# LSTM recurrence moved from fp32 matmuls to a split-fp16 scheme, with power-of-two scaling of weights and state and a new per-step gate reduction

A Trainium2 kernel in raw Bass, reviewed for correctness before it was run.

## The reference

~~~python
import numpy as np
import jax
import jax.numpy as jnp
def _softmax(x, axis=-1):
    return jax.nn.softmax(x, axis=axis)
def _gelu(x):
    return jax.nn.gelu(x, approximate=True)
def _silu(x):
    return jax.nn.silu(x)
def _sigmoid(x):
    return jax.nn.sigmoid(x)
def _layernorm(x, axis=-1, eps=1e-05):
    m = jnp.mean(x, axis=axis, keepdims=True)
    v = jnp.var(x, axis=axis, keepdims=True)
    return (x - m) / jnp.sqrt(v + eps)
def _scatter_add(tgt, idx, src, axis=0):
    return tgt.at[idx].add(src)
def _segment_sum(src, seg, n):
    return jax.ops.segment_sum(src, seg, n)
kernel_name = 'mk_cond_resid_d1_seqx_r4_c7ddbc'
def setup_inputs(seed: int=0):
    np.random.seed(seed)
    _w = jnp.asarray
    def _rec_inputs():
        import jax
        import jax.numpy as jnp
        _rk = jax.random.key(seed)
        x = -0.000125 + 0.9999 * jax.random.normal(jax.random.fold_in(_rk, 1), (2, 1024, 256), jnp.float32)
        _lenS = 1024 - jax.random.randint(jax.random.fold_in(_rk, 7), (2,), 0, max(1, 1024 // 4) + 1, jnp.int32)
        _lenS2 = 1024 - jax.random.randint(jax.random.fold_in(_rk, 8), (2,), 0, max(1, 1024 // 4) + 1, jnp.int32)
        cond_1024 = -0.00493535 + 1.00056 * jax.random.normal(jax.random.fold_in(_rk, 11), (2, 256), jnp.float32)
        return (x, cond_1024)
    x, cond_1024 = _rec_inputs()
    def _L0_cond_setup():
        import jax, jax.numpy as jnp
        import numpy as np
        N, T, D, H = (64, 128, 256, 256)
        def lstm_scan(x, h0, Wx, Wh, b):
            xW = jnp.einsum('ntd,dg->ntg', x, Wx) + b
            Hdim = h0.shape[1]
            c0 = jnp.zeros_like(h0)
            def step(carry, xw_t):
                prev_h, prev_c = carry
                a = xw_t + prev_h @ Wh
                i = jax.nn.sigmoid(a[:, :Hdim])
                f = jax.nn.sigmoid(a[:, Hdim:2 * Hdim])
                o = jax.nn.sigmoid(a[:, 2 * Hdim:3 * Hdim])
                g = jnp.tanh(a[:, 3 * Hdim:])
                next_c = f * prev_c + i * g
                next_h = o * jnp.tanh(next_c)
                return ((next_h, next_c), next_h)
            _, hs = jax.lax.scan(step, (h0, c0), jnp.swapaxes(xW, 0, 1))
            return jnp.swapaxes(hs, 0, 1)
        key = jax.random.key(seed)
        k1, k2, k3, k4 = jax.random.split(key, 4)
        x = jax.random.normal(k1, (N, T, D), dtype=jnp.float32)
        h0 = jax.random.normal(k2, (N, H), dtype=jnp.float32)
        Wx = jax.random.normal(k3, (D, 4 * H), dtype=jnp.float32) / np.sqrt(D)
        Wh = jax.random.normal(k4, (H, 4 * H), dtype=jnp.float32) / np.sqrt(H)
        b = jnp.zeros((4 * H,), dtype=jnp.float32)
        return {'x': x, 'h0': h0, 'Wx': Wx, 'Wh': Wh, 'b': b}
    _L0_cond_all = _L0_cond_setup()
    _L0_cond_in = {k: v for k, v in _L0_cond_all.items() if k in ('Wx', 'Wh', 'b')}
    del _L0_cond_all
    return {'x': x, 'cond_1024': cond_1024, 'L0_cond_Wx': _L0_cond_in['Wx'], 'L0_cond_Wh': _L0_cond_in['Wh'], 'L0_cond_b': _L0_cond_in['b']}
def reference(x, cond_1024, L0_cond_Wx, L0_cond_Wh, L0_cond_b):
    import jax
    import jax.numpy as jnp
    def _L0_cond_ref(x, h0, Wx, Wh, b):
        import jax, jax.numpy as jnp
        import numpy as np
        N, T, D, H = (64, 128, 256, 256)
        def lstm_scan(x, h0, Wx, Wh, b):
            xW = jnp.einsum('ntd,dg->ntg', x, Wx) + b
            Hdim = h0.shape[1]
            c0 = jnp.zeros_like(h0)
            def step(carry, xw_t):
                prev_h, prev_c = carry
                a = xw_t + prev_h @ Wh
                i = jax.nn.sigmoid(a[:, :Hdim])
                f = jax.nn.sigmoid(a[:, Hdim:2 * Hdim])
                o = jax.nn.sigmoid(a[:, 2 * Hdim:3 * Hdim])
                g = jnp.tanh(a[:, 3 * Hdim:])
                next_c = f * prev_c + i * g
                next_h = o * jnp.tanh(next_c)
                return ((next_h, next_c), next_h)
            _, hs = jax.lax.scan(step, (h0, c0), jnp.swapaxes(xW, 0, 1))
            return jnp.swapaxes(hs, 0, 1)
        return lstm_scan(x, h0, Wx, Wh, b)
    x = x + _L0_cond_ref(x, cond_1024, L0_cond_Wx, L0_cond_Wh, L0_cond_b)
    return x
_drawn_inputs = setup_inputs
def setup_inputs(seed=0):
    import zlib
    import numpy as np
    out = dict(_drawn_inputs(seed))
    spreads = {'L0_cond_b': (0.0, 0.1)}
    factors = {}
    for name, (base, spread) in spreads.items():
        noise = np.random.default_rng([zlib.crc32(name.encode()), seed]).standard_normal(out[name].shape)
        drawn = base * np.exp(spread * noise) if base else spread * noise
        out[name] = jnp.asarray(drawn.astype(out[name].dtype))
    for name, factor in factors.items():
        out[name] = (out[name] * factor).astype(out[name].dtype)
    return out
~~~

## The kernel before

This version passed the check below.

~~~python
from contextlib import ExitStack
import concourse.bass as bass
from concourse import mybir
F32 = mybir.dt.float32
ALU = mybir.AluOpType
ACT = mybir.ActivationFunctionType
P = 128
U = 8
GATES = [2, 0, 1, 3]
O, I, F, G = range(4)
def lstm_residual(nc, x_t, h0_t, w_x, w_h, bias, out_t):
    D, T, B = x_t.shape
    H = h0_t.shape[0]
    KD, M = D // P, H // P
    S = M * B
    A = 4 * S
    TB = 512 // B
    NB = T // TB
    with ExitStack() as ctx:
        def sb(name, shape):
            return ctx.enter_context(nc.sbuf_tensor(name, shape, F32))
        def sem(name):
            return ctx.enter_context(nc.semaphore(name))
        x_sb = sb("x_sb", [P, KD, T, B])
        wx_sb = sb("wx_sb", [P, KD, 4 * H])
        wh_sb = sb("wh_sb", [P, M, 4 * H])
        bias_sb = sb("bias_sb", [P, 4 * M])
        xw_sb = sb("xw_sb", [P, T, 4, M, B])
        ident = sb("ident", [P, P])
        h_ring = sb("h_ring", [P, U, M, B])
        acts = sb("acts", [P, 2, 5, S])
        prods = sb("prods", [P, 2, 2, S])
        tanh_c = sb("tanh_c", [P, 2, S])
        out_sb = sb("out_sb", [P, M, T, B])
        gate_ps = [ctx.enter_context(nc.psum_tensor(f"gate_ps{i}", [P, 512], F32)) for i in range(2)]
        xw_ps = [ctx.enter_context(nc.psum_tensor(f"xw_ps{i}", [P, 512], F32)) for i in range(4)]
        x_in = sem("x_in")
        wx_in = sem("wx_in")
        wh_in = sem("wh_in")
        h0_in = sem("h0_in")
        ident_made = sem("ident_made")
        wh_scaled = sem("wh_scaled")
        h0_doubled = sem("h0_doubled")
        c0_cleared = sem("c0_cleared")
        xw_done = sem("xw_done")
        xw_copied = sem("xw_copied")
        gates_done = sem("gates_done")
        acts_done = sem("acts_done")
        prods_done = sem("prods_done")
        c_done = sem("c_done")
        tanh_c_done = sem("tanh_c_done")
        h_done = sem("h_done")
        out_done = sem("out_done")
        out_stored = sem("out_stored")
        block = ctx.enter_context(nc.Block())
        @block.sync
        def _(sp):
            sp.dma_start(wx_sb[:], w_x.rearrange("(k p) n -> p k n", p=P)).then_inc(wx_in, 16)
            sp.dma_start(bias_sb[:], bias).then_inc(wx_in, 16)
            sp.dma_start(x_sb[:], x_t.rearrange("(k p) t b -> p k t b", p=P)).then_inc(x_in, 16)
            sp.dma_start(wh_sb[:], w_h.rearrange("(k p) n -> p k n", p=P)).then_inc(wh_in, 16)
            sp.dma_start(h_ring[:, U - 1], h0_t.rearrange("(m p) b -> p m b", p=P)).then_inc(h0_in, 16)
            out_v = out_t.rearrange("(m p) t b -> p m t b", p=P)
            for n in range(4):
                sp.wait_ge(out_done, T // U // 4 * (n + 1))
                ts = slice(T // 4 * n, T // 4 * (n + 1))
                sp.dma_start(out_v[:, :, ts], out_sb[:, :, ts]).then_inc(out_stored, 16)
            sp.wait_ge(out_stored, 64)
        @block.gpsimd
        def _(pool):
            pool.memset(ident[:], 0.0).then_inc(ident_made, 1)
            pool.wait_ge(ident_made, 1)
            pool.affine_select(out=ident[:], in_=ident[:], compare_op=ALU.not_equal, fill=1.0, base=0,
                               pattern=[[-1, P]], channel_multiplier=1).then_inc(ident_made, 1)
        @block.tensor
        def _(pe):
            pe.wait_ge(wx_in, 32)
            pe.wait_ge(x_in, 16)
            for n in range(NB):
                for c in range(4 * M):
                    q = n * 4 * M + c
                    if q >= 4:
                        pe.wait_ge(xw_copied, q - 3)
                    g, m = GATES[c // M], c % M
                    for k in range(KD):
                        mm = pe.matmul(xw_ps[q % 4][:, :], wx_sb[:, k, g * H + m * P:g * H + (m + 1) * P],
                                       x_sb[:, k, n * TB:(n + 1) * TB, :],
                                       start=(k == 0), stop=(k == KD - 1))
                    mm.then_inc(xw_done, 1)
            pe.wait_ge(ident_made, 2)
            pe.wait_ge(wh_scaled, 2)
            pe.wait_ge(xw_copied, NB * 4 * M)
            pe.wait_ge(h0_doubled, 1)
            with pe.Fori(0, T // U) as r:
                for u in range(U):
                    ps = gate_ps[u % 2]
                    pe.matmul(ps[:, 0:A], ident[:], xw_sb[:, bass.ds(r * U + u, 1)], start=True, stop=False,
                              skip_group_check=True)
                    pe.wait_ge(h_done, r * U + u)
                    for c in range(4 * M):
                        g, m = GATES[c // M], c % M
                        for k in range(M):
                            mm = pe.matmul(ps[:, B * c:B * c + B],
                                           wh_sb[:, k, g * H + m * P:g * H + (m + 1) * P],
                                           h_ring[:, (u - 1) % U, k, :], start=False,
                                           stop=(c == 4 * M - 1 and k == M - 1), skip_group_check=True)
                    mm.then_inc(gates_done, 1)
        @block.scalar
        def _(act):
            with act.Fori(0, T // U) as r:
                for u in range(U):
                    p = u % 2
                    act.wait_ge(gates_done, r * U + u + 1)
                    act.activation(acts[:, p, 0:4, :], gate_ps[p][:, 0:A], ACT.Tanh).then_inc(acts_done, 1)
                    act.wait_ge(c_done, r * U + u + 1)
                    act.activation(tanh_c[:, p, :], acts[:, 1 - p, 4, :], ACT.Tanh, scale=0.5)\
                        .then_inc(tanh_c_done, 1)
        @block.vector
        def _(dve):
            dve.memset(acts[:, 0, 4, :], 0.0).then_inc(c0_cleared, 1)
            for n in range(NB):
                for c in range(4 * M):
                    q = n * 4 * M + c
                    g, m = c // M, c % M
                    dve.wait_ge(xw_done, q + 1)
                    j = GATES[g] * M + m
                    dve.tensor_scalar(xw_sb[:, n * TB:(n + 1) * TB, g, m, :], xw_ps[q % 4][:, :]
                                      .rearrange("p (t b) -> p t b", b=B), bias_sb[:, j:j + 1],
                                      1.0 if g == G else 0.5, ALU.add, ALU.mult).then_inc(xw_copied, 1)
            dve.wait_ge(wh_in, 16)
            dve.tensor_scalar(wh_sb[:, :, 0:3 * H], wh_sb[:, :, 0:3 * H], 0.25, None, ALU.mult)\
               .then_inc(wh_scaled, 1)
            dve.tensor_scalar(wh_sb[:, :, 3 * H:], wh_sb[:, :, 3 * H:], 0.5, None, ALU.mult)\
               .then_inc(wh_scaled, 1)
            dve.wait_ge(h0_in, 16)
            dve.tensor_scalar(h_ring[:, U - 1], h_ring[:, U - 1], 2.0, None, ALU.mult).then_inc(h0_doubled, 1)
            dve.wait_ge(c0_cleared, 1)
            with dve.Fori(0, T // U) as r:
                for u in range(U):
                    p = u % 2
                    dve.wait_ge(acts_done, r * U + u + 1)
                    dve.scalar_tensor_tensor(out=prods[:, p], in0=acts[:, p, I:F + 1], scalar=1.0,
                                             in1=acts[:, p, G:G + 2], op0=ALU.add, op1=ALU.mult)\
                       .then_inc(prods_done, 1)
                    dve.wait_ge(prods_done, r * U + u + 1)
                    dve.scalar_tensor_tensor(out=acts[:, 1 - p, 4], in0=prods[:, p, 1], scalar=0.5,
                                             in1=prods[:, p, 0], op0=ALU.mult, op1=ALU.add)\
                       .then_inc(c_done, 1)
                    dve.wait_ge(tanh_c_done, r * U + u + 1)
                    dve.scalar_tensor_tensor(out=h_ring[:, u].rearrange("p m b -> p (m b)"),
                                             in0=acts[:, p, O], scalar=1.0, in1=tanh_c[:, p],
                                             op0=ALU.add, op1=ALU.mult).then_inc(h_done, 1)
                dve.wait_ge(h_done, r * U + U)
                for m in range(M):
                    ins = dve.scalar_tensor_tensor(out=out_sb[:, m, bass.ds(r * U, U)], in0=h_ring[:, :, m, :],
                                                   scalar=0.5, in1=x_sb[:, m, bass.ds(r * U, U)],
                                                   op0=ALU.mult, op1=ALU.add)
                ins.then_inc(out_done, 1)
def kernel(**inputs):
    import numpy as np
    import concourse.bacc as bacc
    from concourse.bass_utils import run_bass_kernel_spmd
    x = np.asarray(inputs["x"])
    arrays = {
        "x_t": np.ascontiguousarray(x.transpose(2, 1, 0)),
        "h0_t": np.ascontiguousarray(np.asarray(inputs["cond_1024"]).T),
        "w_x": np.ascontiguousarray(inputs["L0_cond_Wx"]),
        "w_h": np.ascontiguousarray(inputs["L0_cond_Wh"]),
        "bias": np.ascontiguousarray(np.asarray(inputs["L0_cond_b"]).reshape(-1, P).T),
    }
    nc = bacc.Bacc("TRN2", target_bir_lowering=False, num_devices=1)
    args = [nc.dram_tensor(n, a.shape, F32, kind="ExternalInput").ap() for n, a in arrays.items()]
    out = nc.dram_tensor("out_t", arrays["x_t"].shape, F32, kind="ExternalOutput").ap()
    lstm_residual(nc, *args, out)
    r = run_bass_kernel_spmd(nc, [arrays], core_ids=[0])
    return np.ascontiguousarray(r.results[0]["out_t"].transpose(2, 1, 0))
~~~

## The change

The recurrent product is rebuilt from fp16 matmuls: `wh` and `h` are each scaled by powers of two and split into a high and a low fp16 part. Three partial products, w_lo·h_hi, w_hi·h_hi and w_hi·h_lo, stand in for one fp32 product. The weight scale comes at run time from the largest absolute weight, and the Tanh activation's `scale=unscale` undoes it. The low part of `h` gets its own PSUM columns, so one matmul per weight tile serves both halves of `h`, and a VectorE reduction adds the two column sets. Step 0 uses the unsplit fp32 `wh_sb` and `h0_sb`, and step t+1's input term is issued before `h` of step t is ready.

~~~diff
--- before.py
+++ after.py
@@ -1,35 +1,54 @@
 from contextlib import ExitStack
 import concourse.bass as bass
 from concourse import mybir
 F32 = mybir.dt.float32
+F16 = mybir.dt.float16
+I32 = mybir.dt.int32
 ALU = mybir.AluOpType
 ACT = mybir.ActivationFunctionType
+AX = mybir.AxisListType
+RMAX = bass.bass_isa.ReduceOp.max
 P = 128
 U = 8
 GATES = [2, 0, 1, 3]
 O, I, F, G = range(4)
+H_BITS = 14
+W_TOP = 14
+LEAST = 2.0 ** -46
 def lstm_residual(nc, x_t, h0_t, w_x, w_h, bias, out_t):
     D, T, B = x_t.shape
     H = h0_t.shape[0]
     KD, M = D // P, H // P
     S = M * B
-    A = 4 * S
+    C = 4 * M
     TB = 512 // B
     NB = T // TB
     with ExitStack() as ctx:
-        def sb(name, shape):
-            return ctx.enter_context(nc.sbuf_tensor(name, shape, F32))
+        def sb(name, shape, dt=F32):
+            return ctx.enter_context(nc.sbuf_tensor(name, shape, dt))
         def sem(name):
             return ctx.enter_context(nc.semaphore(name))
         x_sb = sb("x_sb", [P, KD, T, B])
         wx_sb = sb("wx_sb", [P, KD, 4 * H])
         wh_sb = sb("wh_sb", [P, M, 4 * H])
-        bias_sb = sb("bias_sb", [P, 4 * M])
-        xw_sb = sb("xw_sb", [P, T, 4, M, B])
+        w_hi = sb("w_hi", [P, M, 4 * H], F16)
+        w_lo = sb("w_lo", [P, M, 4 * H], F16)
+        w_scaled = sb("w_scaled", [P, M, 4 * H])
+        bias_sb = sb("bias_sb", [P, C])
+        w_max = sb("w_max", [P, 1])
+        w_top = sb("w_top", [P, 1])
+        scale_w = sb("scale_w", [P, 1])
+        scale_a = sb("scale_a", [P, 2])
+        unscale = sb("unscale", [P, 1])
+        xw_sb = sb("xw_sb", [P, T, C, B])
         ident = sb("ident", [P, P])
+        h0_sb = sb("h0_sb", [P, M, B])
+        h_parts = sb("h_parts", [P, 2, M, 2, B], F16)
         h_ring = sb("h_ring", [P, U, M, B])
+        sums = sb("sums", [P, 2, C * B])
         acts = sb("acts", [P, 2, 5, S])
+        o_gate = sb("o_gate", [P, 2, S])
         prods = sb("prods", [P, 2, 2, S])
         tanh_c = sb("tanh_c", [P, 2, S])
         out_sb = sb("out_sb", [P, M, T, B])
         gate_ps = [ctx.enter_context(nc.psum_tensor(f"gate_ps{i}", [P, 512], F32)) for i in range(2)]
@@ -38,29 +57,35 @@
         wx_in = sem("wx_in")
         wh_in = sem("wh_in")
         h0_in = sem("h0_in")
         ident_made = sem("ident_made")
-        wh_scaled = sem("wh_scaled")
-        h0_doubled = sem("h0_doubled")
-        c0_cleared = sem("c0_cleared")
+        w_max_done = sem("w_max_done")
+        w_top_done = sem("w_top_done")
+        scales_done = sem("scales_done")
+        w_cut = sem("w_cut")
+        h0_scaled = sem("h0_scaled")
         xw_done = sem("xw_done")
         xw_copied = sem("xw_copied")
         gates_done = sem("gates_done")
+        sums_done = sem("sums_done")
         acts_done = sem("acts_done")
         prods_done = sem("prods_done")
         c_done = sem("c_done")
+        o_done = sem("o_done")
         tanh_c_done = sem("tanh_c_done")
+        h_hi_done = sem("h_hi_done")
         h_done = sem("h_done")
+        h_lo_done = sem("h_lo_done")
         out_done = sem("out_done")
         out_stored = sem("out_stored")
         block = ctx.enter_context(nc.Block())
         @block.sync
         def _(sp):
+            sp.dma_start(wh_sb[:], w_h.rearrange("(k p) n -> p k n", p=P)).then_inc(wh_in, 16)
             sp.dma_start(wx_sb[:], w_x.rearrange("(k p) n -> p k n", p=P)).then_inc(wx_in, 16)
             sp.dma_start(bias_sb[:], bias).then_inc(wx_in, 16)
             sp.dma_start(x_sb[:], x_t.rearrange("(k p) t b -> p k t b", p=P)).then_inc(x_in, 16)
-            sp.dma_start(wh_sb[:], w_h.rearrange("(k p) n -> p k n", p=P)).then_inc(wh_in, 16)
-            sp.dma_start(h_ring[:, U - 1], h0_t.rearrange("(m p) b -> p m b", p=P)).then_inc(h0_in, 16)
+            sp.dma_start(h0_sb[:], h0_t.rearrange("(m p) b -> p m b", p=P)).then_inc(h0_in, 16)
             out_v = out_t.rearrange("(m p) t b -> p m t b", p=P)
             for n in range(4):
                 sp.wait_ge(out_done, T // U // 4 * (n + 1))
                 ts = slice(T // 4 * n, T // 4 * (n + 1))
@@ -71,90 +96,150 @@
             pool.memset(ident[:], 0.0).then_inc(ident_made, 1)
             pool.wait_ge(ident_made, 1)
             pool.affine_select(out=ident[:], in_=ident[:], compare_op=ALU.not_equal, fill=1.0, base=0,
                                pattern=[[-1, P]], channel_multiplier=1).then_inc(ident_made, 1)
+            pool.wait_ge(w_max_done, 1)
+            pool.partition_all_reduce(w_top[:], w_max[:], P, RMAX).then_inc(w_top_done, 1)
+        def w_tile(w, c, k):
+            at = GATES[c // M] * H + c % M * P
+            return w[:, k, at:at + P]
         @block.tensor
         def _(pe):
             pe.wait_ge(wx_in, 32)
             pe.wait_ge(x_in, 16)
             for n in range(NB):
-                for c in range(4 * M):
-                    q = n * 4 * M + c
+                for c in range(C):
+                    q = n * C + c
                     if q >= 4:
                         pe.wait_ge(xw_copied, q - 3)
-                    g, m = GATES[c // M], c % M
                     for k in range(KD):
-                        mm = pe.matmul(xw_ps[q % 4][:, :], wx_sb[:, k, g * H + m * P:g * H + (m + 1) * P],
+                        mm = pe.matmul(xw_ps[q % 4][:, :], w_tile(wx_sb, c, k),
                                        x_sb[:, k, n * TB:(n + 1) * TB, :],
                                        start=(k == 0), stop=(k == KD - 1))
                     mm.then_inc(xw_done, 1)
+            def step_ps(p):
+                return gate_ps[p][:, 0:C * 2 * B].rearrange("p (c s b) -> p c s b", c=C, s=2)
+            def put_inputs(p, t):
+                pe.matmul(step_ps(p)[:, :, 0, :], ident[:], xw_sb[:, t], start=True, stop=False,
+                          skip_group_check=True)
+            def product(p):
+                h = h_parts[:, 1 - p]
+                for c in range(C):
+                    for k in range(M):
+                        pe.matmul(step_ps(p)[:, c, 0, :], w_tile(w_lo, c, k), h[:, k, 0, :],
+                                  start=False, stop=False, skip_group_check=True)
+                yield
+                for c in range(C):
+                    for k in range(M):
+                        mm = pe.matmul(step_ps(p)[:, c], w_tile(w_hi, c, k), h[:, k],
+                                       start=False, stop=(c == C - 1 and k == M - 1), skip_group_check=True)
+                mm.then_inc(gates_done, 1)
+            def steps(r, n):
+                for u in range(n):
+                    p = (u + 1) % 2
+                    put_inputs(p, bass.ds(r * U + u + 1, 1))
+                    halves = product(p)
+                    pe.wait_ge(h_hi_done, r * U + u + 1)
+                    next(halves)
+                    pe.wait_ge(h_lo_done, r * U + u + 1)
+                    next(halves, None)
             pe.wait_ge(ident_made, 2)
-            pe.wait_ge(wh_scaled, 2)
-            pe.wait_ge(xw_copied, NB * 4 * M)
-            pe.wait_ge(h0_doubled, 1)
-            with pe.Fori(0, T // U) as r:
-                for u in range(U):
-                    ps = gate_ps[u % 2]
-                    pe.matmul(ps[:, 0:A], ident[:], xw_sb[:, bass.ds(r * U + u, 1)], start=True, stop=False,
-                              skip_group_check=True)
-                    pe.wait_ge(h_done, r * U + u)
-                    for c in range(4 * M):
-                        g, m = GATES[c // M], c % M
-                        for k in range(M):
-                            mm = pe.matmul(ps[:, B * c:B * c + B],
-                                           wh_sb[:, k, g * H + m * P:g * H + (m + 1) * P],
-                                           h_ring[:, (u - 1) % U, k, :], start=False,
-                                           stop=(c == 4 * M - 1 and k == M - 1), skip_group_check=True)
-                    mm.then_inc(gates_done, 1)
+            pe.wait_ge(xw_copied, NB * C)
+            pe.wait_ge(h0_scaled, 1)
+            put_inputs(0, slice(0, 1))
+            for c in range(C):
+                for k in range(M):
+                    mm = pe.matmul(step_ps(0)[:, c, 0, :], w_tile(wh_sb, c, k), h0_sb[:, k, :],
+                                   start=False, stop=True, skip_group_check=True)
+            mm.then_inc(gates_done, 1)
+            pe.wait_ge(w_cut, 2)
+            with pe.Fori(0, T // U - 1) as r:
+                steps(r, U)
+            steps(T // U - 1, U - 1)
         @block.scalar
         def _(act):
+            act.wait_ge(scales_done, 4)
             with act.Fori(0, T // U) as r:
                 for u in range(U):
                     p = u % 2
-                    act.wait_ge(gates_done, r * U + u + 1)
-                    act.activation(acts[:, p, 0:4, :], gate_ps[p][:, 0:A], ACT.Tanh).then_inc(acts_done, 1)
+                    act.wait_ge(sums_done, r * U + u + 1)
+                    act.activation(acts[:, p, 0:4, :], sums[:, p], ACT.Tanh, scale=unscale[:, 0:1])\
+                        .then_inc(acts_done, 1)
                     act.wait_ge(c_done, r * U + u + 1)
                     act.activation(tanh_c[:, p, :], acts[:, 1 - p, 4, :], ACT.Tanh, scale=0.5)\
                         .then_inc(tanh_c_done, 1)
         @block.vector
         def _(dve):
-            dve.memset(acts[:, 0, 4, :], 0.0).then_inc(c0_cleared, 1)
+            dve.wait_ge(wh_in, 16)
+            dve.tensor_reduce(w_max[:], wh_sb[:], AX.XY, ALU.max, apply_absolute_value=True)\
+               .then_inc(w_max_done, 1)
+            dve.memset(acts[:, 0, 4, :], 0.0)
+            dve.wait_ge(w_top_done, 1)
+            top_bits = w_top[:].bitcast(I32)
+            dve.tensor_scalar(top_bits, top_bits, 0x7F800000, None, ALU.bitwise_and).then_inc(w_top_done, 1)
+            dve.wait_ge(w_top_done, 2)
+            dve.tensor_scalar(w_top[:], w_top[:], LEAST, None, ALU.max).then_inc(w_top_done, 1)
+            dve.wait_ge(w_top_done, 3)
+            dve.tensor_scalar(scale_w[:].bitcast(I32), top_bits, -1.0, float((254 + W_TOP) << 23),
+                              ALU.mult, ALU.add).then_inc(scales_done, 1)
+            dve.tensor_scalar(unscale[:], w_top[:], 2.0 ** -(W_TOP + H_BITS), None, ALU.mult)\
+               .then_inc(scales_done, 1)
+            dve.wait_ge(scales_done, 2)
+            dve.tensor_scalar(scale_a[:, 0:1], scale_w[:], 2.0 ** (H_BITS - 1), None, ALU.mult)\
+               .then_inc(scales_done, 1)
+            dve.tensor_scalar(scale_a[:, 1:2], scale_w[:], 2.0 ** H_BITS, None, ALU.mult)\
+               .then_inc(scales_done, 1)
+            dve.wait_ge(scales_done, 4)
             for n in range(NB):
-                for c in range(4 * M):
-                    q = n * 4 * M + c
-                    g, m = c // M, c % M
+                for c in range(C):
+                    q = n * C + c
                     dve.wait_ge(xw_done, q + 1)
-                    j = GATES[g] * M + m
-                    dve.tensor_scalar(xw_sb[:, n * TB:(n + 1) * TB, g, m, :], xw_ps[q % 4][:, :]
-                                      .rearrange("p (t b) -> p t b", b=B), bias_sb[:, j:j + 1],
-                                      1.0 if g == G else 0.5, ALU.add, ALU.mult).then_inc(xw_copied, 1)
-            dve.wait_ge(wh_in, 16)
-            dve.tensor_scalar(wh_sb[:, :, 0:3 * H], wh_sb[:, :, 0:3 * H], 0.25, None, ALU.mult)\
-               .then_inc(wh_scaled, 1)
-            dve.tensor_scalar(wh_sb[:, :, 3 * H:], wh_sb[:, :, 3 * H:], 0.5, None, ALU.mult)\
-               .then_inc(wh_scaled, 1)
+                    j = GATES[c // M] * M + c % M
+                    g = int(c // M == G)
+                    dve.tensor_scalar(xw_sb[:, n * TB:(n + 1) * TB, c, :],
+                                      xw_ps[q % 4][:, :].rearrange("p (t b) -> p t b", b=B),
+                                      bias_sb[:, j:j + 1], scale_a[:, g:g + 1], ALU.add, ALU.mult)\
+                       .then_inc(xw_copied, 1)
+            dve.tensor_scalar(wh_sb[:, :, 0:3 * H], wh_sb[:, :, 0:3 * H], 0.5, None, ALU.mult)\
+               .then_inc(w_cut, 1)
             dve.wait_ge(h0_in, 16)
-            dve.tensor_scalar(h_ring[:, U - 1], h_ring[:, U - 1], 2.0, None, ALU.mult).then_inc(h0_doubled, 1)
-            dve.wait_ge(c0_cleared, 1)
+            dve.tensor_scalar(h0_sb[:], h0_sb[:], scale_a[:, 1:2], None, ALU.mult)\
+               .then_inc(h0_scaled, 1)
+            dve.wait_ge(w_cut, 1)
+            dve.tensor_scalar(w_scaled[:], wh_sb[:], scale_w[:, 0:1], None, ALU.mult)
+            dve.tensor_scalar(w_hi[:], wh_sb[:], scale_w[:, 0:1], None, ALU.mult).then_inc(w_cut, 1)
+            dve.wait_ge(w_cut, 2)
+            dve.tensor_tensor(w_lo[:], w_scaled[:], w_hi[:], ALU.subtract).then_inc(w_cut, 1)
             with dve.Fori(0, T // U) as r:
                 for u in range(U):
                     p = u % 2
+                    dve.wait_ge(gates_done, r * U + u + 1)
+                    dve.tensor_reduce(sums[:, p].rearrange("p (c b) -> p c b", b=B),
+                                      gate_ps[p][:, 0:C * 2 * B]
+                                      .rearrange("p (c s b) -> p c b s", c=C, s=2), AX.X, ALU.add)\
+                       .then_inc(sums_done, 1)
                     dve.wait_ge(acts_done, r * U + u + 1)
                     dve.scalar_tensor_tensor(out=prods[:, p], in0=acts[:, p, I:F + 1], scalar=1.0,
                                              in1=acts[:, p, G:G + 2], op0=ALU.add, op1=ALU.mult)\
                        .then_inc(prods_done, 1)
                     dve.wait_ge(prods_done, r * U + u + 1)
                     dve.scalar_tensor_tensor(out=acts[:, 1 - p, 4], in0=prods[:, p, 1], scalar=0.5,
                                              in1=prods[:, p, 0], op0=ALU.mult, op1=ALU.add)\
                        .then_inc(c_done, 1)
+                    dve.tensor_scalar(o_gate[:, p], acts[:, p, O], 1.0, 2.0 ** (H_BITS - 1),
+                                      ALU.add, ALU.mult).then_inc(o_done, 1)
+                    dve.wait_ge(o_done, r * U + u + 1)
                     dve.wait_ge(tanh_c_done, r * U + u + 1)
-                    dve.scalar_tensor_tensor(out=h_ring[:, u].rearrange("p m b -> p (m b)"),
-                                             in0=acts[:, p, O], scalar=1.0, in1=tanh_c[:, p],
-                                             op0=ALU.add, op1=ALU.mult).then_inc(h_done, 1)
-                dve.wait_ge(h_done, r * U + U)
+                    o, tc = (a[:, p].rearrange("p (m b) -> p m b", b=B) for a in (o_gate, tanh_c))
+                    dve.tensor_tensor(h_parts[:, p, :, 0, :], o, tc, ALU.mult).then_inc(h_hi_done, 1)
+                    dve.tensor_tensor(h_ring[:, u], o, tc, ALU.mult).then_inc(h_done, 1)
+                    dve.wait_ge(h_done, r * U + u + 1)
+                    dve.wait_ge(h_hi_done, r * U + u + 1)
+                    dve.tensor_tensor(h_parts[:, p, :, 1, :], h_ring[:, u], h_parts[:, p, :, 0, :],
+                                      ALU.subtract).then_inc(h_lo_done, 1)
                 for m in range(M):
                     ins = dve.scalar_tensor_tensor(out=out_sb[:, m, bass.ds(r * U, U)], in0=h_ring[:, :, m, :],
-                                                   scalar=0.5, in1=x_sb[:, m, bass.ds(r * U, U)],
+                                                   scalar=2.0 ** -H_BITS, in1=x_sb[:, m, bass.ds(r * U, U)],
                                                    op0=ALU.mult, op1=ALU.add)
                 ins.then_inc(out_done, 1)
 def kernel(**inputs):
     import numpy as np
~~~

## The check

The check is the build for the chip, then a run in the instruction-level simulator with its race detector on. The run must end, and the outputs must be finite and agree with the reference within bounds. The ways it can end:

A. it passes
B. a data race: two accesses to the same memory (SBUF, PSUM or DRAM) that nothing orders, a PSUM bank conflict among them
C. a semaphore race: a wait that different increments can meet, or an increment or clear that is not ordered with a wait and can change what the wait sees
D. deadlock or hang: instructions wait on each other for ever, whether the build finds the cycle, the simulator stops, or the run times out
E. NaN or inf turns up in an output or on the way
F. wrong values: finite, but they differ from the reference by more than the check allows
G. a read of memory that was never written or still holds another tile's data, or an access out of bounds
H. the build refuses the kernel: no space, an operand or instruction that the hardware rules do not allow, or a check of the builder such as low-precision accumulation
I. the chip stops the program with an error

## The review, before the run

Sizes: B=2, T=1024, M=KD=2, C=8, S=4, NB=4. SBUF use is roughly 130 KiB per partition. PSUM uses 6 of 8 banks.

**Gate PSUM, the riskiest area.** `step_ps(p)` views columns 0..31 as (c, s, b), with s=0 for the main sum and s=1 for w_hi·h_lo.
- In a normal step, `put_inputs` writes s=0 with `start=True`. The w_lo matmuls add to s=0. The w_hi matmuls target `step_ps(p)[:, c]`, so they write both s=0 and s=1.
- By the Trainium skill's PSUM page, `first_mm` clears written-bits over the whole bank. The first w_hi matmul therefore overwrites s=1 and the second accumulates. Steps 1 to 1023 are sound.
- Step 0 is different. `put_inputs(0, slice(0, 1))` writes `[:, :, 0, :]`, and the h0 matmuls write `step_ps(0)[:, c, 0, :]`. Nothing writes s=1 of `gate_ps[0]`: columns 2,3, 6,7, …, 30,31. There is no memset of `gate_ps`, and `start=True` clears bits, not data.
- VectorE has no special case for step 0. After `gates_done` reaches 1 it runs `tensor_reduce(sums[:, p]…, gate_ps[p][:, 0:C * 2 * B]…"p c b s", AX.X, ALU.add)`, which adds s=1 to s=0 for all 16 gate columns.
- The first write to those s=1 columns comes at step 2, too late. The simulator holds NaN there, so all of `sums[:, 0]` becomes NaN. Tanh, c and h follow, and every later step and output is poisoned.

**Gate bank reuse.** `put_inputs` for step t writes bank t%2, last read by the reduction of step t-2. PE has already waited `h_lo_done >= t-1`, which VectorE posts after that reduction. Safe.

**`w_cut`.** PE waits for 2, but `w_lo` is increment 3. The first use of `w_lo` follows `h_hi_done >= 1`, posted later in VectorE's in-order stream. The earlier version already relied on in-order completion, since only the last `ins` of the output loop increments. Safe.

**Scaled `wh_sb` in step 0.** PE waits `h0_scaled`, posted after the 0.5 scaling on the same engine. Later VectorE accesses to `wh_sb` only read it. Safe.

**Cell-state memset without a semaphore.** `acts[:, 0, 4, :]` is followed by VectorE waits on its own later increments (`w_top_done` 2 and 3). Safe.

**Counts.**
- `w_top_done`: one from GpSimd, then two from VectorE, waited at 1, 2 and 3 in order.
- `scales_done`: 4 increments, waited at 2 and 4.
- `gates_done`: 1 + 127·8 + 7 = 1024, matching VectorE's 128·8 waits.
- `h_hi_done` and `h_lo_done` reach 1024; PE waits to 1023.
- `xw_copied`: 32. `out_done`: 128, in quarters of 32.
- No wait cycle found.

**`h_parts`, `sums`, `o_gate`.**
- `h_parts[:, t%2]` is rewritten two steps later, after `gates_done` has covered its PE reader.
- `sums[:, p]` is rewritten after `acts_done`.
- `o_gate` is read after `o_done`.

**Numerics outside step 0.**
- `scale_w` is 2^14/w_top. The integer arithmetic uses multiples of 2^23, so it is exact in fp32.
- `scale_w`·2^14·`unscale` is 1. The sigmoid halving appears in both `scale_a[:, 0]` and `wh_sb`.
- `h_ring` holds 2^14·h, undone by 2^-14 at the output.
- `w_hi` stays below 32768 and `h_hi` at or below 16384, both within fp16.

**Build.** Operand ranks resemble forms that already passed. `partition_all_reduce` and the bitcast `bitwise_and` are new and carry a small risk.

The least trusted place is the step-0 reduction over `gate_ps[0]`. Its root cause is a never-written read. Because the simulator supplies NaN there, the likeliest first symptom is a non-finite value, with an uninitialised-read report as the main alternative.

Chances: A 7%, B 2%, C 1%, D 1%, E 49%, F 4%, G 30%, H 5%, I 1%.

Forecast: E

## The result

The version read memory that it had not written, or went out of bounds.

~~~text
RuntimeError: Attempt to read data for psum tensor gate_ps0 (id: 1) accessed memory that's partially uninitialized
~~~

## The repair

A later version passed the same check. Against the failing version:

~~~diff
--- before.py
+++ after.py
@@ -65,6 +65,7 @@
         h0_scaled = sem("h0_scaled")
         xw_done = sem("xw_done")
         xw_copied = sem("xw_copied")
+        ps_cleared = sem("ps_cleared")
         gates_done = sem("gates_done")
         sums_done = sem("sums_done")
         acts_done = sem("acts_done")
@@ -145,13 +146,14 @@
             pe.wait_ge(ident_made, 2)
             pe.wait_ge(xw_copied, NB * C)
             pe.wait_ge(h0_scaled, 1)
+            pe.wait_ge(ps_cleared, 1)
             put_inputs(0, slice(0, 1))
             for c in range(C):
                 for k in range(M):
                     mm = pe.matmul(step_ps(0)[:, c, 0, :], w_tile(wh_sb, c, k), h0_sb[:, k, :],
                                    start=False, stop=True, skip_group_check=True)
             mm.then_inc(gates_done, 1)
-            pe.wait_ge(w_cut, 2)
+            pe.wait_ge(w_cut, 4)
             with pe.Fori(0, T // U - 1) as r:
                 steps(r, U)
             steps(T // U - 1, U - 1)
@@ -173,6 +175,7 @@
             dve.tensor_reduce(w_max[:], wh_sb[:], AX.XY, ALU.max, apply_absolute_value=True)\
                .then_inc(w_max_done, 1)
             dve.memset(acts[:, 0, 4, :], 0.0)
+            dve.memset(gate_ps[0][:, 0:C * 2 * B], 0.0).then_inc(ps_cleared, 1)
             dve.wait_ge(w_top_done, 1)
             top_bits = w_top[:].bitcast(I32)
             dve.tensor_scalar(top_bits, top_bits, 0x7F800000, None, ALU.bitwise_and).then_inc(w_top_done, 1)
@@ -205,9 +208,9 @@
             dve.tensor_scalar(h0_sb[:], h0_sb[:], scale_a[:, 1:2], None, ALU.mult)\
                .then_inc(h0_scaled, 1)
             dve.wait_ge(w_cut, 1)
-            dve.tensor_scalar(w_scaled[:], wh_sb[:], scale_w[:, 0:1], None, ALU.mult)
+            dve.tensor_scalar(w_scaled[:], wh_sb[:], scale_w[:, 0:1], None, ALU.mult).then_inc(w_cut, 1)
             dve.tensor_scalar(w_hi[:], wh_sb[:], scale_w[:, 0:1], None, ALU.mult).then_inc(w_cut, 1)
-            dve.wait_ge(w_cut, 2)
+            dve.wait_ge(w_cut, 3)
             dve.tensor_tensor(w_lo[:], w_scaled[:], w_hi[:], ALU.subtract).then_inc(w_cut, 1)
             with dve.Fori(0, T // U) as r:
                 for u in range(U):
~~~

## Which parts matter

Each of these was run through the same check:

- the repair without its part at lines 148 to 148 (from `put_inputs(0, slice(0, 1))`) of the failing version: passed the check
- the repair without its part at lines 154 to 154 (from `pe.wait_ge(w_cut, 2)`) of the failing version: passed the check
- the repair without its part at lines 176 to 176 (from `dve.wait_ge(w_top_done, 1)`) of the failing version: deadlocked ("DeadlockException: Deadlock detected! / simulate(): machine quiescent with 46 timeline(s) still parked — deadlock: /   core 0 I-1108: parked on SemWait { wait: SyncWait { sync_type: semaphore, id: 96, ant_name: Some("barrier_Pool_Activation_PE_DVE_SP_gather"), wait_mode: sem_ge_imm, wait_value: Some(4), wait_reg: None }, receive_overhead_ns: 8 }")
- the repair without its part at lines 208 to 210 (from `dve.tensor_scalar(w_scaled[:], wh_sb[:], scale_w[:, 0:1], None, ALU.mu`) of the failing version: deadlocked ("DeadlockException: Deadlock detected! / simulate(): machine quiescent with 11 timeline(s) still parked — deadlock: /   core 0 I-1109: parked on SemWait { wait: SyncWait { sync_type: semaphore, id: 96, ant_name: Some("barrier_Pool_Activation_PE_DVE_SP_gather"), wait_mode: sem_ge_imm, wait_value: Some(4), wait_reg: None }, receive_overhead_ns: 8 }")
- only the part of the repair at lines 68 to 68 (from `gates_done = sem("gates_done")`) of the failing version: read memory that it had not written, or went out of bounds, as before
- only the part of the repair at lines 154 to 154 (from `pe.wait_ge(w_cut, 2)`) of the failing version: read memory that it had not written, or went out of bounds, as before

## Why

The fault is an unwritten half of one PSUM bank at step 0.

`step_ps(p)` views columns 0 to 31 of a gate bank as (c, s, b) with C=8 and B=2. Slot s=0 holds the main sum and slot s=1 holds w_hi·h_lo. In a looped step the w_hi matmuls write both slots, because their output is `step_ps(p)[:, c]`.

Step 0 has its own code. `put_inputs(0, slice(0, 1))` writes `step_ps(p)[:, :, 0, :]`, and the h0 matmuls write `step_ps(0)[:, c, 0, :]`. Together they write 16 of the 32 columns. The `start=True` there clears written-bits over the bank but puts no data into s=1.

VectorE treats step 0 like any other step. At r=0, u=0 it has p=0 and waits for `gates_done` to reach 1. It then runs `tensor_reduce` over `gate_ps[p][:, 0:C * 2 * B]`, which is all 32 columns. That read covers 16 written and 16 unwritten columns, which matches "psum tensor gate_ps0 ... partially uninitialized". The read itself was refused, so no sum was formed.

The message names no instruction. The first accumulating matmuls into unwritten s=1 columns are not the source. They occur on `gate_ps1` at step 1, after the step-0 reduction. The repair never clears `gate_ps1`, and it passes.

The curing line is `dve.memset(gate_ps[0][:, 0:C * 2 * B], 0.0)`. Step 0 overwrites s=0, leaves s=1 at zero, and the reduction adds zero. This is a real cure, because the absent term at step 0 is then exactly zero.

The runs sort the rest of the repair:

- **`pe.wait_ge(ps_cleared, 1)`** is not needed to pass, since the repair without it passed. The memset precedes VectorE's 32 `xw_copied` increments, and PE already waits for all of them.
- **`pe.wait_ge(w_cut, 4)`** is not needed either, since the repair with the old wait of 2 passed. The first use of `w_lo` still follows `h_hi_done`, which VectorE posts after it cuts the weights.
- **The declaration of `ps_cleared` alone, and the `w_cut` wait of 4 alone,** each left the original error in place.

Both deadlocks came from removing increments while a wait for them stayed. The tool text names only a barrier wait, so the chains below come from the code.

- **Without the memset part.** PE stops at `pe.wait_ge(ps_cleared, 1)`, which stands before the step-0 `gates_done` increment. Nothing increments `ps_cleared`. VectorE then stops at its first `gates_done` wait.
- **Without the `w_scaled` part.** Only three `w_cut` increments remain, all before VectorE's loop. PE posts step 0 and then stops at `pe.wait_ge(w_cut, 4)`, before its own loop. VectorE gets through step 0 and waits for `gates_done` of 2.

So the memset deadlock does not show by itself that the memset cures the read. That rests on the passing runs, which contain the memset, and on the column count.

The memset alone, with no `w_cut` change, was not run. The runs also do not settle whether the increment on `w_scaled` and the wait of 3 are needed: taking them out was tried only with PE still waiting for 4. They do not touch `gate_ps0`.

## On a chip

Yes, it could do harm: by the Trainium skill's PSUM page, PSUM data persists across kernels within a process, so step 0 would add whatever the s=1 columns last held into the gate sums, with no error raised. The first kernel of a fresh process reads 0.0 there, so it could come out right by luck. This rests on that page and the code; no chip run is shown.

## The review in hindsight

The review named the cause exactly: "Nothing writes s=1 of `gate_ps[0]`", read by the 32-column `tensor_reduce` at step 0. It chose the wrong letter, E, and gave G 30%.

The step that went wrong is "Because the simulator supplies NaN there, the likeliest first symptom is a non-finite value". That assumes the read completes and hands on a NaN, and it was not checked. The read was refused first. In the code, the reduction over `gate_ps[p][:, 0:C * 2 * B]` is itself the earliest faulty event, and every NaN that the review's chain computes lies after it. With the root cause already described as "a never-written read", the letter for that read was the one to take.

Its other closures held up where runs touch them. It called the early `w_cut` wait safe because `w_lo` is used only after `h_hi_done`. The repair also passed with PE still waiting for 2.

## What to carry to other kernels

When a change widens an accumulator's layout and gives the first step its own code, list the columns that the first step writes and compare them with the columns the shared consumer reads. A matmul that starts a group clears written-bits, not data, so columns it does not write stay unwritten or stale. When the cause is a never-written PSUM read, the simulator may, as here, stop at that read before any NaN reaches an output. When adding a wait, count its increments: two partial repairs here deadlocked because a wait was left without enough of them.
